# A change to a kernel

A Trainium2 kernel in Tile for eight cores. Each change is traced through the code before it is run; then its result is given, and at the end why.

## The inputs

From the reference program:

~~~python
kernel_name = 'mk_conv_attn_hybrid_d2_conv_nchw256_r2_8e67aa'
~~~

The reference program's inputs, by name, type and shape, before any split over the cores:

~~~text
x: bfloat16 [2, 128, 32, 32]
L0_conv_gn_weight: bfloat16 [128]
L0_conv_gn_bias: bfloat16 [128]
L0_conv_qkv_weight: bfloat16 [384, 128]
L0_conv_out_weight: bfloat16 [128, 128]
L0_conv_out_bias: bfloat16 [128]
L1_attn_Wk: bfloat16 [128, 128]
L1_attn_bk: bfloat16 [128]
L1_attn_Wq: bfloat16 [128, 128]
L1_attn_bq: bfloat16 [128]
L1_attn_Wv: bfloat16 [128, 128]
L1_attn_bv: bfloat16 [128]
L1_attn_Wr: bfloat16 [128, 128]
L1_attn_br: bfloat16 [128]
L1_ffn_Wr: bfloat16 [128, 8]
L1_ffn_br: bfloat16 [8]
L1_ffn_ln_g: bfloat16 [8, 128]
L1_ffn_ln_b: bfloat16 [8, 128]
L1_ffn_W1: bfloat16 [8, 128, 512]
L1_ffn_b1: bfloat16 [8, 512]
L1_ffn_W2: bfloat16 [8, 512, 128]
L1_ffn_b2: bfloat16 [8, 128]
~~~

## The kernel

This version passes the check below. Parts that the changes do not touch are left out, as marked.

~~~python
import math
import ml_dtypes
import numpy as np
import concourse.bass as bass
from concourse import mybir
AF = mybir.ActivationFunctionType
ALU = mybir.AluOpType
AX = mybir.AxisListType
BF = mybir.dt.bfloat16
F32 = mybir.dt.float32
I32 = mybir.dt.int32
RG = [list(range(8))]
EPS = 1e-5
# ... lines 14 to 16 left out
def kernel(tc, ins, outs):
    nc = tc.nc
    out = outs[0]
    PE, ACT, DVE, POOL, SP = (mybir.EngineType.PE, mybir.EngineType.Activation, mybir.EngineType.DVE,
# ... lines 21 to 25 left out
    cb = np.concatenate([eye, np.ones((128, 128), np.float32), one0, hmask], axis=1)
# ... lines 27 to 29 left out
    cfm = np.concatenate([gmask, hm4, np.full((128, 2), -0.5, np.float32), np.full((128, 1), EPS, np.float32),
                          np.full((128, 9), math.e, np.float32)], axis=1)
# ... lines 32 to 36 left out
    with (
        tc.sbuf_pool(name="const", bufs=1) as cp,
        tc.sbuf_pool(name="work", bufs=2) as wp,
        tc.psum_pool(name="psT", bufs=4) as psT,
        tc.psum_pool(name="psM", bufs=4) as psM,
    ):
        def mm_tile(shape, dt=F32):
            return psM.tile(shape, dt, name="mm", tag="mm")
        def bank(shape):
            return psT.tile(shape, F32, name="t", tag="t")
        def nosync(a, b):
            tc.add_manual_dep(a.ins, b.ins.name,
                              mybir.DependencyInfo(mybir.DependencyClass.NoSync, mybir.DependencyReason.DATA),
                              reason="engine order")
        x_sb = [cp.tile([128, 1024], BF, name=f"x{b}") for b in range(2)]
        xv = ins["x"][:].rearrange("b c h w -> b c (h w)")
        nc.sync.dma_start(out=x_sb[0][:], in_=xv[0])
        cbf = cp.tile([128, 512], BF, name="cbf_sb")
        nc.scalar.dma_start(out=cbf[:, 0:128], in_=cbf_d[:, 0:128])
        qkvw = cp.tile([128, 3, 128], BF, name="qkvw")
        nc.scalar.dma_start(out=qkvw[:], in_=ins["L0_conv_qkv_weight"][:].rearrange("(t p) c -> p t c", p=128))
        nc.scalar.preload_act_table_set("natural_log_exp_and_others")
        ident, onesb, one0b = cbf[:, 0:128], cbf[:, 128:256], cbf[:, 256:384]
        hmask3 = cbf[:, 384:512].rearrange("p (h v) -> p h v", h=8)
        rows = cp.tile([32, 128], BF, name="rows")
        nc.gpsimd.memset(rows[:], 0.0)
        row0 = cp.tile([128, 2, 128], BF, name="row0")
        nc.gpsimd.memset(row0[:], 0.0)
        cf = cp.tile([128, 144], F32, name="cf_sb")
        nc.sync.dma_start(out=cf[:], in_=cf_d[:])
        gmaskf, hm4f, mhalf, epst, etile = cf[:, 0:128], cf[:, 128:132], cf[:, 132:134], cf[:, 134:135], cf[:, 135:143]
        for i, n in enumerate(["L0_conv_gn_weight", "L0_conv_gn_bias"]):
            nc.sync.dma_start(out=rows[i : i + 1, :], in_=ins[n][:].unsqueeze(0))
        nc.sync.dma_start(out=x_sb[1][:], in_=xv[1])
        nc.sync.dma_start(out=cbf[:, 128:512], in_=cbf_d[:, 128:512])
        pid = nc.gpsimd.partition_id()
        rows2 = cp.tile([32, 128], BF, name="rows2")
        nc.gpsimd.memset(rows2[:], 0.0)
        wsm = cp.tile([128, 5, 128], BF, name="wsm")
        for i, n in enumerate(["L0_conv_out_weight", "L1_attn_Wk", "L1_attn_Wq", "L1_attn_Wv", "L1_attn_Wr"]):
            nc.sync.dma_start(out=wsm[:, i, :], in_=ins[n][:])
        nc.sync.dma_start(out=rows2[8:16, :], in_=ins["L1_ffn_ln_g"][:])
        nc.sync.dma_start(out=rows2[16:24, :], in_=ins["L1_ffn_ln_b"][:])
        w1_sb = cp.tile([128, 8, 512], BF, name="w1_sb")
        w2_sb = cp.tile([128, 8, 512], BF, name="w2_sb")
        for hf in range(2):
            nc.sync.dma_start(out=w1_sb[:, 4 * hf : 4 * hf + 4, :],
                              in_=ins["L1_ffn_W1"][4 * hf : 4 * hf + 4].rearrange("e d h -> d e h"))
        for hf in range(2):
            nc.sync.dma_start(out=w2_sb[:, 4 * hf : 4 * hf + 4, :].rearrange("p e (hc d) -> p e hc d", hc=4),
                              in_=ins["L1_ffn_W2"][4 * hf : 4 * hf + 4].rearrange("e (p hc) d -> p e hc d", hc=4))
        xo = cp.tile([128, 2, 128], BF, name="xo")
        def own(b):
            nc.gpsimd.tensor_copy(
                out=xo[:, b, :].unsqueeze(2),
                in_=x_sb[b][:].rearrange("p (d j) -> p d j", j=8)[:, :, bass.ds(pid, 1)])
        own(0)
        nc.gpsimd.dma_start(out=row0[0:1, 0, :], in_=ins["L0_conv_out_bias"][:].unsqueeze(0))
        own(1)
        nc.gpsimd.dma_start(out=row0[0:1, 1, :], in_=ins["L1_attn_bq"][:].unsqueeze(0))
        for i, n in enumerate(["L1_attn_br", "L1_attn_bv"]):
            nc.gpsimd.dma_start(out=rows2[i : i + 1, :], in_=ins[n][:].unsqueeze(0))
        esl = cp.tile([128, 2, 128], BF, name="esl")
        nc.gpsimd.dma_start(out=esl[:].rearrange("p e t -> p (e t)"), in_=esel_d[:])
        b1_sb = cp.tile([128, 512], BF, name="b1_sb")
        for g in range(4):
            nc.gpsimd.dma_start(out=b1_sb[32 * g : 32 * g + 8, :], in_=ins["L1_ffn_b1"][:])
        wr_sb = cp.tile([128, 8], BF, name="wr_sb")
        nc.gpsimd.dma_start(out=wr_sb[:], in_=ins["L1_ffn_Wr"][:])
        fbr = cp.tile([128, 8], BF, name="fbr")
        nc.gpsimd.dma_start(out=fbr[:], in_=ins["L1_ffn_br"][:].unsqueeze(0).broadcast_to([128, 8]))
        b2_sb = cp.tile([8, 128], BF, name="b2_sb")
        nc.gpsimd.dma_start(out=b2_sb[:], in_=ins["L1_ffn_b2"][:])
        ez = [cp.tile([128, 4, 2, 48], BF, name=f"ez{b}") for b in range(2)]
        va = [cp.tile([128, 8, 17], BF, name=f"va{b}") for b in range(2)]
        for b in range(2):
            nc.gpsimd.memset(ez[b][:], 0.0)
            nc.gpsimd.memset(va[b][:, :, 16:17], 1.0)
        identf = cp.tile([128, 128], F32, name="identf")
        nc.gpsimd.tensor_copy(out=identf[:], in_=ident)
# ... lines 117 to 183 stand in the diff
                    kt = 4 * i + t
# ... lines 185 to 207 stand in the diff
                                 start=(kt == 0 and h == 0), stop=(kt == 7 and h == 3))
        def normalise(po, on):
# ... lines 210 to 241 stand in the diff
            nc.vector.memset(mpad[:], 0.0)
# ... lines 243 to 249 stand in the diff
            nc.vector.tensor_tensor(out=mpad[:, :, 0:1], in0=mh[:, :, 0:1], in1=mh[:, :, 1:2], op=ALU.min)
            pm = mm_tile([128, 128], BF)
            nc.tensor.transpose(pm[:], mpad[:].rearrange("p h i -> p (h i)"), ident)
            mT = wp.tile([128, 128], BF, name="mT", bufs=1)
            nc.vector.tensor_copy(out=mT[:], in_=pm[:])
# ... lines 255 to 261 stand in the diff
                    for j in range(4):
                        kt = 4 * i + j
                        nc.tensor.matmul(t[:, j, :], lhsT=k[32 * h : 32 * h + 32, 128 * kt : 128 * kt + 128],
                                         rhs=q[32 * h : 32 * h + 32, :], start=False, stop=(j == 3))
                    nc.scalar.activation(out=pt_sb[:, 4 * i : 4 * i + 4, h, :], in_=t[:], func=AF.Exp)
            po = mm_tile([128, 4, 33])
            for h in range(4):
                pv_mm(po, pt_sb, v, h, range(8))
            normalise(po, on)
        def rstd(b, dst, var, act):
            if act:
                nc.scalar.activation(out=dst, in_=var, func=AF.Ln, bias=epst)
                nc.scalar.activation(out=dst, in_=dst, func=AF.Exp, scale=-0.5)
# ... lines 275 to 309 stand in the diff
            nc.vector.tensor_scalar(out=dg[:], in0=ident, scalar1=nm[:, 0:1], scalar2=None, op0=ALU.mult)
            nc.tensor.matmul(pkq[:, 0, :], lhsT=onesb, rhs=dg[:], start=False, stop=True)
# ... lines 312 to 317 stand in the diff
            pc = mm_tile([128, 17])
            for s in range(2):
                for qd in range(4):
# ... lines 321 to 327 stand in the diff
                (recv,) = cc.sems
# ... lines 329 to 360 stand in the diff
            nc.vector.tensor_reduce(out=cs[:].unsqueeze(2), in_=cw[:].rearrange("p s v -> p v s"), axis=AX.X, op=ALU.add)
            rz = wp.tile([128, 1], F32, name="rz")
            nc.vector.reciprocal(rz[:], cs[:, 16:17])
# ... lines 364 to 373 stand in the diff
            nc.vector.tensor_add(out=t2[:], in0=po2[:], in1=t1[:])
            st = wp.tile([128, 6], F32, name="st2")
            nc.vector.bn_stats(st[:], t2[:])
            mv = wp.tile([128, 2], F32, name="mv2")
            nc.vector.bn_aggr(mv[:], st[:])
            ve = wp.tile([128, 2], F32, name="ve2")
            nc.vector.tensor_scalar(out=ve[:, 0:1], in0=mv[:, 1:2], scalar1=1.0 + EPS, scalar2=EPS * EPS, op0=ALU.mult, op1=ALU.add)
            nc.vector.tensor_scalar(out=ve[:, 1:2], in0=mv[:, 1:2], scalar1=1.0, scalar2=EPS, op0=ALU.mult, op1=ALU.add)
# ... lines 382 to 406 stand in the diff
            nc.vector.tensor_add(out=L[:], in0=pl[:], in1=fbr[:])
            top = wp.tile([128, 8], F32, name="top")
            nc.vector.max(top[:], L[:])
            nb = wp.tile([128, 1], F32, name="nb")
            nc.vector.tensor_scalar(out=nb[:], in0=top[:, 0:1], scalar1=top[:, 1:2], scalar2=-0.5, op0=ALU.add, op1=ALU.mult)
# ... lines 412 to 470 stand in the diff
            with tc.collective(replica_groups=RG, shared_outs=[allx[:]], sems=1) as cc:
# ... lines 472 to 533 stand in the diff
~~~

## The check

Each version is built for the chip and then run in the instruction-level simulator with its race detector on. The run must end, and the outputs must be finite and agree with the reference within bounds. A version can fail by a data race, a semaphore race, a deadlock, NaN or inf, wrong values, a read of memory that it has not written, or a refusal by the build. The simulator fills memory that was never written with NaN and refuses most reads of bytes that still belong to an earlier tile. Tile gives a tile its slot at its first write; tiles of one tag take their slots in the order in which the code first writes them, while other ready work may be reordered; a deadlock over slots is found when the kernel is built. The race detector takes semaphore waits and drains, with what follows from them, as order. Queue order serves between TensorE's matmuls and transposes, except in the row-tile case below; on another engine it does not order a compute instruction's write after an earlier compute instruction's read, whatever the distance. It also counts as data races, when nothing orders them, two engines on one PSUM bank and 32-partition quadrant, reads included; two matmuls from different row tiles of one tiling mode into one bank and quadrant; and two Pool instructions in which different Q7 cores both read or both write the same 16 partitions, the cores being counted from each operand's start partition. A wait on an engine's compute instruction covers its earlier compute instructions. Most reads of SBUF or PSUM bytes last written under another tensor's name are refused, padding included.

## Change 1, to the kernel above

~~~diff
--- before.py
+++ after.py
@@ -117,67 +117,79 @@
         wrf = cp.tile([128, 8], F32, name="wrf")
         nc.gpsimd.tensor_copy(out=wrf[:], in_=wr_sb[:])
         wqkvT = cp.tile([128, 3, 128], BF, name="wqkvT")
-        pt = mm_tile([128, 3, 128], BF)
-        for t in range(3):
-            nc.tensor.transpose(pt[:, t, :], qkvw[:, t, :], ident)
-        nc.scalar.activation(
-            out=wqkvT[:].rearrange("c t (n i) -> c n t i", n=4),
-            in_=pt[:].rearrange("c t p -> c (t p)").rearrange("c (n t i) -> c n t i", n=4, t=3),
-            func=AF.Copy)
         cols = cp.tile([128, 32], F32, name="cols")
-        pt = mm_tile([128, 32], BF)
-        nc.tensor.transpose(pt[:], rows[:], ident[0:32, 0:32])
-        nc.vector.tensor_copy(out=cols[:], in_=pt[:])
         gbb = cp.tile([128, 1], BF, name="gbb")
-        nc.vector.tensor_copy(out=gbb[:], in_=cols[:, 1:2])
-        pt = mm_tile([128, 2])
-        nc.tensor.matmul(pt[:, 0:1], lhsT=wqkvT[:, 0, :], rhs=gbb[:], start=True, stop=True)
-        nc.tensor.matmul(pt[:, 1:2], lhsT=wqkvT[:, 2, :], rhs=gbb[:], start=True, stop=True)
         beta = cp.tile([128, 2], F32, name="beta")
-        nc.vector.tensor_copy(out=beta[:], in_=pt[:])
+        def s_w1():
+            pt = mm_tile([128, 3, 128], BF)
+            for t in range(3):
+                nc.tensor.transpose(pt[:, t, :], qkvw[:, t, :], ident)
+            nc.scalar.activation(
+                out=wqkvT[:].rearrange("c t (n i) -> c n t i", n=4),
+                in_=pt[:].rearrange("c t p -> c (t p)").rearrange("c (n t i) -> c n t i", n=4, t=3),
+                func=AF.Copy)
+            yield
+            pt = mm_tile([128, 32], BF)
+            nc.tensor.transpose(pt[:], rows[:], ident[0:32, 0:32])
+            nc.vector.tensor_copy(out=cols[:], in_=pt[:])
+            nc.vector.tensor_copy(out=gbb[:], in_=cols[:, 1:2])
+            yield
+            pt = mm_tile([128, 2])
+            nc.tensor.matmul(pt[:, 0:1], lhsT=wqkvT[:, 0, :], rhs=gbb[:], start=True, stop=True)
+            nc.tensor.matmul(pt[:, 1:2], lhsT=wqkvT[:, 2, :], rhs=gbb[:], start=True, stop=True)
+            nc.vector.tensor_copy(out=beta[:], in_=pt[:])
+            yield
         INV = 1.0 / math.sqrt(128.0)
-        K, V, Q, FLAG = [None] * 2, [None] * 2, [None] * 2, [None] * 2
-        def gn(b):
+        K, V, Q, XN, FLAG, ON, T1, PKQ, ALLP, QT, R2 = ([None, None] for _ in range(11))
+        PT = [cp.tile([128, 8, 4, 128], BF, name=f"pT{b}") for b in range(2)]
+        def s_gn(b):
             st = wp.tile([128, 2, 6], F32, name="gst")
-            for i in range(2):
-                nc.vector.bn_stats(st[:, i, :], x_sb[b][:, 512 * i : 512 * i + 512])
             mv = wp.tile([128, 2], F32, name="gmv")
+            nc.vector.bn_stats(st[:, 0, :], x_sb[b][:, 0:512])
+            if b == 1:
+                yield
+            nc.vector.bn_stats(st[:, 1, :], x_sb[b][:, 512:1024])
             nc.vector.bn_aggr(mv[:], st[:])
             nc.vector.scalar_tensor_tensor(out=mv[:, 1:2], in0=mv[:, 0:1], scalar=mv[:, 0:1], in1=mv[:, 1:2],
                                            op0=ALU.mult, op1=ALU.add)
+            yield
             pg = mm_tile([128, 2])
             nc.tensor.matmul(pg[:], lhsT=gmaskf, rhs=mv[:], start=True, stop=True)
+            yield
             gs = wp.tile([128, 4], F32, name="gs")
             nc.vector.tensor_copy(out=gs[:, 0:2], in_=pg[:])
             nc.vector.scalar_tensor_tensor(out=gs[:, 2:3], in0=gs[:, 0:1], scalar=gs[:, 0:1], in1=gs[:, 1:2],
                                            op0=ALU.mult, op1=ALU.subtract)
-            nc.scalar.activation(out=gs[:, 3:4], in_=gs[:, 2:3], func=AF.Ln, scale=-1.0, bias=epst)
-            nc.scalar.activation(out=gs[:, 3:4], in_=gs[:, 3:4], func=AF.Exp, scale=-0.5)
+            if b == 0:
+                nc.scalar.activation(out=gs[:, 3:4], in_=gs[:, 2:3], func=AF.Ln, scale=-1.0, bias=epst)
+                nc.scalar.activation(out=gs[:, 3:4], in_=gs[:, 3:4], func=AF.Exp, scale=-0.5)
+            else:
+                nc.gpsimd.tensor_scalar(out=gs[:, 3:4], in0=gs[:, 2:3], scalar1=-1.0, scalar2=EPS, op0=ALU.mult, op1=ALU.add)
+                nc.gpsimd.tensor_tensor(out=gs[:, 3:4], in0=gs[:, 3:4], in1=mhalf[:, 0:1], op=ALU.pow)
+            yield
             nc.vector.tensor_mul(out=gs[:, 3:4], in0=gs[:, 3:4], in1=cols[:, 0:1])
             xno = wp.tile([128, 128], BF, name="xno")
             xn = wp.tile([128, 1024], BF, name="xn")
-            for o, i in ((xn[:, 0:512], x_sb[b][:, 0:512]), (xno[:], xo[:, b, :]), (xn[:, 512:1024], x_sb[b][:, 512:1024])):
-                nc.vector.tensor_scalar(out=o, in0=i, scalar1=gs[:, 0:1], scalar2=gs[:, 3:4], op0=ALU.subtract, op1=ALU.mult)
-            return xn, xno
-        def qkv(b, xn, xno):
             q = wp.tile([128, 128], BF, name="q")
             k = wp.tile([128, 1024], BF, name="k")
             v = wp.tile([128, 8, 4, 33], BF, name="v")
             nc.gpsimd.memset(v[:, :, :, 32:33], 1.0)
-            for i in range(2):
-                pk = mm_tile([128, 512])
-                nc.tensor.matmul(pk[:], lhsT=wqkvT[:, 1, :], rhs=xn[:, 512 * i : 512 * i + 512], start=True, stop=True)
-                if b == 0 and i == 0:
-                    nc.scalar.activation(out=k[:, 512 * i : 512 * i + 512], in_=pk[:], func=AF.Copy)
-                else:
-                    nc.vector.tensor_copy(out=k[:, 512 * i : 512 * i + 512], in_=pk[:])
-                if i == 0:
-                    pq = mm_tile([128, 128])
-                    nc.tensor.matmul(pq[:], lhsT=wqkvT[:, 0, :], rhs=xno[:], start=True, stop=True)
-                    nc.vector.tensor_scalar(out=q[:], in0=pq[:], scalar1=beta[:, 0:1], scalar2=INV, op0=ALU.add, op1=ALU.mult)
-            K[b], V[b], Q[b] = k, v, q
-        def vproj(b, xn):
-            v = V[b]
+            K[b], V[b], Q[b], XN[b] = k, v, q, xn
+            ps = []
+            for o, i, w in ((xn[:, 0:512], x_sb[b][:, 0:512], 1), (xno[:], xo[:, b, :], 0), (xn[:, 512:1024], x_sb[b][:, 512:1024], 1)):
+                nc.vector.tensor_scalar(out=o, in0=i, scalar1=gs[:, 0:1], scalar2=gs[:, 3:4], op0=ALU.subtract, op1=ALU.mult)
+                p = mm_tile([128, 512 if w else 128])
+                nc.tensor.matmul(p[:], lhsT=wqkvT[:, w, :], rhs=o, start=True, stop=True)
+                ps.append(p)
+            nc.scalar.activation(out=k[:, 0:512], in_=ps[0][:], func=AF.Copy)
+            nc.vector.tensor_scalar(out=q[:], in0=ps[1][:], scalar1=beta[:, 0:1], scalar2=INV, op0=ALU.add, op1=ALU.mult)
+            if b == 0:
+                nc.scalar.activation(out=k[:, 512:1024], in_=ps[2][:], func=AF.Copy)
+            else:
+                nc.vector.tensor_copy(out=k[:, 512:1024], in_=ps[2][:])
+            yield
+        def s_v(b):
+            xn, v = XN[b], V[b]
             for i in range(2):
                 pv = mm_tile([128, 4, 128])
                 for t in range(4):
@@ -185,23 +197,44 @@
                     nc.tensor.matmul(pv[:, t, :], lhsT=xn[:, 128 * kt : 128 * kt + 128], rhs=wqkvT[:, 2, :],
                                      start=True, stop=True)
                 o, a = v[:, 4 * i : 4 * i + 4, :, 0:32], pv[:].rearrange("p t (h d) -> p t h d", h=4)
-                if i == 0:
+                if b == 0 and i == 0:
                     nc.scalar.activation(out=o, in_=a, func=AF.Copy)
                 else:
                     nc.vector.tensor_copy(out=o, in_=a)
-        def flag(b):
-            mq = wp.tile([128, 2], F32, name="mq")
+                yield
+        def s_flag(b):
+            mq = wp.tile([128, 3], F32, name="mq")
+            nc.vector.tensor_reduce(out=mq[:, 1:2], in_=K[b][:, 0:512], axis=AX.X, op=ALU.max, apply_absolute_value=True)
+            yield
+            nc.vector.tensor_reduce(out=mq[:, 2:3], in_=K[b][:, 512:1024], axis=AX.X, op=ALU.max, apply_absolute_value=True)
             nc.vector.tensor_reduce(out=mq[:, 0:1], in_=Q[b][:], axis=AX.X, op=ALU.max, apply_absolute_value=True)
-            nc.vector.tensor_reduce(out=mq[:, 1:2], in_=K[b][:], axis=AX.X, op=ALU.max, apply_absolute_value=True)
+            nc.vector.tensor_tensor(out=mq[:, 1:2], in0=mq[:, 1:2], in1=mq[:, 2:3], op=ALU.max)
             mp = wp.tile([128, 1], F32, name="mp")
             nc.vector.tensor_mul(out=mp[:], in0=mq[:, 0:1], in1=mq[:, 1:2])
+            yield
             pf = mm_tile([1, 4])
             nc.tensor.matmul(pf[:], lhsT=mp[:], rhs=hm4f, start=True, stop=True)
+            yield
             mx = wp.tile([1, 1], F32, name="mx")
             nc.vector.tensor_reduce(out=mx[:], in_=pf[:], axis=AX.X, op=ALU.max)
             fl = cp.tile([1, 1], I32, name=f"fl{b}")
             nc.vector.tensor_scalar(out=fl[:], in0=mx[:], scalar1=SAFE, scalar2=None, op0=ALU.is_gt)
-            FLAG[b] = nc.values_load(fl[:], engines=(PE, ACT, DVE))
+            FLAG[b] = fl
+            yield
+        def s_t(b):
+            k, q = K[b], Q[b]
+            for i in range(2):
+                for pr in range(2):
+                    ts = [bank([128, 4, 128]) for _ in range(2)]
+                    for j in range(4):
+                        kt = 4 * i + j
+                        for hh in range(2):
+                            h = 2 * pr + hh
+                            nc.tensor.matmul(ts[hh][:, j, :], lhsT=k[32 * h : 32 * h + 32, 128 * kt : 128 * kt + 128],
+                                             rhs=q[32 * h : 32 * h + 32, :], start=True, stop=True)
+                    for hh in range(2):
+                        nc.scalar.activation(out=PT[b][:, 4 * i : 4 * i + 4, 2 * pr + hh, :], in_=ts[hh][:], func=AF.Exp)
+                    yield
         def pv_mm(po, pt_sb, v, h, kts):
             for kt in kts:
                 nc.tensor.matmul(po[:, h, :], lhsT=pt_sb[:, kt, h, :], rhs=v[:, kt, h, :],
@@ -210,32 +243,20 @@
             rc = wp.tile([128, 4], F32, name="rc")
             nc.vector.reciprocal(rc[:].unsqueeze(2), po[:, :, 32:33])
             nc.vector.tensor_tensor(out=on[:], in0=po[:, :, 0:32], in1=rc[:].unsqueeze(2).broadcast_to([128, 4, 32]), op=ALU.mult)
-        def attn(b):
-            k, v, q = K[b], V[b], Q[b]
-            pt_sb = wp.tile([128, 8, 4, 128], BF, name="pT")
-            steps = [(pr, i) for i in range(2) for pr in range(2)]
-            for n, (pr, i) in enumerate(steps):
-                ts = [bank([128, 4, 128]) for _ in range(2)]
-                for j in range(4):
-                    kt = 4 * i + j
-                    for hh in range(2):
-                        h = 2 * pr + hh
-                        nc.tensor.matmul(ts[hh][:, j, :], lhsT=k[32 * h : 32 * h + 32, 128 * kt : 128 * kt + 128],
-                                         rhs=q[32 * h : 32 * h + 32, :], start=True, stop=True)
-                for hh in range(2):
-                    nc.scalar.activation(out=pt_sb[:, 4 * i : 4 * i + 4, 2 * pr + hh, :], in_=ts[hh][:], func=AF.Exp)
-            return pt_sb
-        def attn_pv(b, pt_sb):
-            v = V[b]
+        def s_pv(b):
             po = mm_tile([128, 4, 33])
-            for pr, i in [(pr, i) for i in range(2) for pr in range(2)]:
-                for hh in range(2):
-                    pv_mm(po, pt_sb, v, 2 * pr + hh, range(4 * i, 4 * i + 4))
+            for i in range(2):
+                for h in range(4):
+                    pv_mm(po, PT[b], V[b], h, range(4 * i, 4 * i + 4))
+                yield
             on = wp.tile([128, 4, 32], BF, name="on")
             normalise(po, on)
-            with tc.If(FLAG[b] > 0):
+            ON[b] = on
+            yield
+            fl = nc.values_load(FLAG[b][:], engines=(PE, ACT, DVE))
+            with tc.If(fl > 0):
                 attn_safe(b, on)
-            return on
+            yield
         def attn_safe(b, on):
             k, v, q = K[b], V[b], Q[b]
             mpad = wp.tile([128, 4, 32], BF, name="mpad", bufs=1)
@@ -243,7 +264,7 @@
             mh = wp.tile([128, 4, 2], F32, name="mh", bufs=1)
             for h in range(4):
                 for i in range(2):
-                    s = bank([128, 512])
+                    s = mm_tile([128, 512])
                     nc.tensor.matmul(s[:], lhsT=q[32 * h : 32 * h + 32, :], rhs=k[32 * h : 32 * h + 32, 512 * i : 512 * i + 512],
                                      start=True, stop=True)
                     nc.vector.tensor_reduce(out=mh[:, h, i : i + 1], in_=s[:], axis=AX.X, op=ALU.max, negate=True)
@@ -255,7 +276,7 @@
             pt_sb = wp.tile([128, 8, 4, 128], BF, name="pT2", bufs=1)
             for h in range(4):
                 for i in range(2):
-                    t = bank([128, 4, 128])
+                    t = mm_tile([128, 4, 128])
                     nc.tensor.matmul(t[:], lhsT=onesb[32 * h : 32 * h + 1, :],
                                      rhs=mT[32 * h : 32 * h + 1, :].unsqueeze(1).broadcast_to([1, 4, 128]),
                                      start=True, stop=False)
@@ -275,35 +296,83 @@
             else:
                 nc.vector.tensor_scalar(out=dst, in0=var, scalar1=EPS, scalar2=None, op0=ALU.add)
                 nc.gpsimd.tensor_tensor(out=dst, in0=dst, in1=mhalf[:, 0:1], op=ALU.pow)
-        def proj(b, on):
+        wsmT = cp.tile([128, 5, 128], BF, name="wsmT")
+        cols2 = cp.tile([128, 32], F32, name="cols2")
+        bvb = cp.tile([128, 1], BF, name="bvb")
+        dconst = cp.tile([128, 1], F32, name="dconst")
+        gd = cp.tile([128, 8], F32, name="gd")
+        M = cp.tile([128, 8, 128], BF, name="M")
+        wt = cp.tile([128, 8, 512], BF, name="wt")
+        woT, wkT, wrT = wsmT[:, 0, :], wsmT[:, 1, :], wsmT[:, 4, :]
+        wkqvT = wsmT[:, 1:4, :]
+        def s_w2():
+            pt = mm_tile([128, 5, 128], BF)
+            for t in range(5):
+                nc.tensor.transpose(pt[:, t, :], wsm[:, t, :], ident)
+            nc.vector.tensor_copy(out=wsmT[:], in_=pt[:])
+            yield
+            pt = mm_tile([128, 32], BF)
+            nc.tensor.transpose(pt[:], rows2[:], ident[0:32, 0:32])
+            nc.vector.tensor_copy(out=cols2[:], in_=pt[:])
+            nc.vector.tensor_copy(out=bvb[:], in_=cols2[:, 1:2])
+            nc.gpsimd.tensor_tensor(out=gd[:], in0=cols2[:, 16:24], in1=cols2[:, 8:16], op=ALU.subtract)
+            nc.gpsimd.tensor_scalar(out=gd[:], in0=gd[:], scalar1=1.0 / 128, scalar2=1.0, op0=ALU.mult, op1=ALU.mult)
+            for e in range(8):
+                nc.gpsimd.tensor_scalar(out=M[:, e, :], in0=ident, scalar1=cols2[:, 8 + e : 9 + e], scalar2=gd[:, e : e + 1],
+                                        op0=ALU.mult, op1=ALU.add)
+            yield
+            pt = mm_tile([128, 1])
+            nc.tensor.matmul(pt[:], lhsT=wrT, rhs=bvb[:], start=True, stop=True)
+            nc.vector.tensor_add(out=dconst[:], in0=pt[:], in1=cols2[:, 0:1])
+            yield
+        def s_wf():
+            for r in range(2):
+                pw = [bank([128, 512]) for _ in range(4)]
+                for g in range(4):
+                    nc.tensor.matmul(pw[g][:], lhsT=esl[32 * g : 32 * g + 8, r, :], rhs=b1_sb[32 * g : 32 * g + 8, :],
+                                     start=True, stop=False)
+                yield
+                for g in range(4):
+                    e = 4 * r + g
+                    nc.tensor.matmul(pw[g][:], lhsT=M[:, e, :], rhs=w1_sb[:, e, :], start=False, stop=True)
+                    nc.scalar.activation(out=wt[:, e, :], in_=pw[g][:], func=AF.Copy)
+                    yield
+        def s_chain(b):
             pot = mm_tile([128, 128], BF)
-            nc.tensor.transpose(pot[:], on[:].rearrange("p h d -> p (h d)"), ident)
-            oT = wp.tile([128, 128], BF, name="oT")
-            nc.vector.tensor_scalar(out=oT[:], in0=pot[:], scalar1=beta[:, 1:2], scalar2=None, op0=ALU.add)
+            nc.tensor.transpose(pot[:], ON[b][:].rearrange("p h d -> p (h d)"), ident)
             p1 = mm_tile([128, 128])
             nc.tensor.matmul(p1[:], lhsT=xo[:, b, :], rhs=ident, start=True, stop=False)
             nc.tensor.matmul(p1[:], lhsT=one0b, rhs=row0[:, 0, :], start=False, stop=False)
+            oT = wp.tile([128, 128], BF, name="oT")
+            nc.vector.tensor_scalar(out=oT[:], in0=pot[:], scalar1=beta[:, 1:2], scalar2=None, op0=ALU.add)
+            yield
             nc.tensor.matmul(p1[:], lhsT=oT[:], rhs=woT, start=False, stop=True)
             st = wp.tile([128, 6], F32, name="st1")
             nc.vector.bn_stats(st[:], p1[:])
             mv = wp.tile([128, 2], F32, name="mv1")
             nc.vector.bn_aggr(mv[:], st[:])
             rs = wp.tile([128, 1], F32, name="rs1")
-            rstd(b, rs[:], mv[:, 1:2], b == 1)
+            t1 = wp.tile([128, 128], F32, name="t1")
+            T1[b] = t1
+            if b == 1:
+                nc.scalar.activation(out=rs[:], in_=mv[:, 1:2], func=AF.Ln, bias=epst)
+                nc.scalar.activation(out=rs[:], in_=rs[:], func=AF.Exp, scale=-0.5)
+            else:
+                nc.vector.tensor_scalar(out=rs[:], in0=mv[:, 1:2], scalar1=EPS, scalar2=None, op0=ALU.add)
+                nc.gpsimd.tensor_tensor(out=rs[:], in0=rs[:], in1=mhalf[:, 0:1], op=ALU.pow)
+                nc.vector.tensor_scalar(out=t1[:], in0=p1[:], scalar1=dconst[:, 0:1], scalar2=None, op0=ALU.add)
+            yield
             tn = wp.tile([128, 128], BF, name="tn")
             nc.vector.tensor_scalar(out=tn[:], in0=p1[:], scalar1=mv[:, 0:1], scalar2=rs[:, 0:1], op0=ALU.subtract, op1=ALU.mult)
-            t1 = wp.tile([128, 128], F32, name="t1")
-            if b == 0:
-                nc.vector.tensor_scalar(out=t1[:], in0=p1[:], scalar1=dconst[:, 0:1], scalar2=None, op0=ALU.add)
-            else:
+            if b == 1:
                 nc.scalar.activation(out=t1[:], in_=p1[:], func=AF.Identity, bias=dconst[:, 0:1])
-            return t1, tn
-        def lin_a(b, tn):
+            yield
             pkT = mm_tile([128, 128])
             nc.tensor.matmul(pkT[:], lhsT=wkT, rhs=tn[:], start=True, stop=True)
             pkq = mm_tile([128, 3, 128])
             nc.tensor.matmul(pkq[:], lhsT=tn[:], rhs=wkqvT, start=True, stop=False)
             nc.tensor.matmul(pkq[:, 1, :], lhsT=one0b, rhs=row0[:, 1, :], start=False, stop=False)
+            PKQ[b] = pkq
             nm = wp.tile([128, 1], BF, name="nm")
             nc.vector.tensor_reduce(out=nm[:], in_=pkT[:], axis=AX.X, op=ALU.max, negate=True)
             dg = wp.tile([128, 128], BF, name="dg")
@@ -312,6 +381,7 @@
             pay = wp.tile([128, 18], F32, name="pay")
             nc.vector.tensor_copy(out=va[b][:, :, 0:16], in_=pkq[:, 2, :].rearrange("p (h v) -> p h v", h=8))
             nc.vector.tensor_copy(out=pay[:, 17:18], in_=nm[:])
+            yield
             nc.scalar.activation(out=ez[b][:, :, :, 0:16],
                                  in_=pkq[:, 0, :].rearrange("p (q s i) -> p q s i", q=4, s=2), func=AF.Exp)
             ezf = ez[b][:].rearrange("p q s i -> p (q s i)")
@@ -321,7 +391,8 @@
                     nc.tensor.matmul(pc[32 * qd : 32 * qd + 32, :], lhsT=ezf[:, 96 * qd + 32 * s : 96 * qd + 32 * s + 32],
                                      rhs=va[b][:, 2 * qd + s, :], start=(s == 0), stop=(s == 1))
             nc.vector.tensor_copy(out=pay[:, 0:17], in_=pc[:])
-            return pkq, pay
+            ALLP[b] = xchg(pay)
+            yield
         def xchg(pay):
             allp = wp.tile([128, 8, 18], F32, name="allp")
             with tc.collective(replica_groups=RG, shared_outs=[allp[:]], sems=1) as cc:
@@ -329,32 +400,38 @@
                 cc.remote_dma_broadcast_einops(allp[:], pay[:], remote_sem=recv, repeat="R p f -> S p R f")
                 cc.wait_inc(recv, 16, acquire=[allp[:]])
             return allp
-        def qsoft(b, pkq):
+        def s_q(b):
+            pkq = PKQ[b]
             qm = wp.tile([128, 8], F32, name="qm")
             q3 = pkq[:, 1, :].rearrange("p (h c) -> p h c", h=8)
             nc.vector.tensor_reduce(out=qm[:].unsqueeze(2), in_=q3, axis=AX.X, op=ALU.max)
             qe = wp.tile([128, 8, 16], F32, name="qe")
             nc.vector.tensor_tensor(out=qe[:], in0=q3, in1=qm[:].unsqueeze(2).broadcast_to([128, 8, 16]), op=ALU.subtract)
-            ex = nc.scalar.activation(out=qe[:], in_=qe[:], func=AF.Exp)
+            nc.scalar.activation(out=qe[:], in_=qe[:], func=AF.Exp)
+            yield
             qs = wp.tile([128, 8], F32, name="qs")
             nc.vector.tensor_reduce(out=qs[:].unsqueeze(2), in_=qe[:], axis=AX.X, op=ALU.add)
             nc.vector.reciprocal(qs[:], qs[:])
             qn = wp.tile([128, 8, 16], BF, name="qn")
             nc.vector.tensor_tensor(out=qn[:], in0=qe[:], in1=qs[:].unsqueeze(2).broadcast_to([128, 8, 16]), op=ALU.mult)
+            yield
             pqt = mm_tile([128, 128], BF)
             nc.tensor.transpose(pqt[:], qn[:].rearrange("p h c -> p (h c)"), ident)
             qT = wp.tile([128, 128], BF, name="qT")
             nc.vector.tensor_copy(out=qT[:], in_=pqt[:])
-            return qT, ex
-        def lin_b(b, allp, qT, t1):
+            QT[b] = qT
+            yield
+        def s_b(b):
+            allp, qT, t1 = ALLP[b], QT[b], T1[b]
             nM = wp.tile([128, 1], F32, name="nM")
             nc.vector.tensor_reduce(out=nM[:], in_=allp[:, :, 17], axis=AX.X, op=ALU.min)
             w = wp.tile([128, 8], F32, name="w")
+            nc.vector.tensor_scalar(out=w[:], in0=allp[:, :, 17], scalar1=-1.0, scalar2=nM[:, 0:1], op0=ALU.mult, op1=ALU.add)
             if b == 0:
-                nc.scalar.activation(out=w[:], in_=allp[:, :, 17], func=AF.Exp, scale=-1.0, bias=nM[:, 0:1])
+                nc.scalar.activation(out=w[:], in_=w[:], func=AF.Exp)
             else:
-                nc.vector.tensor_scalar(out=w[:], in0=allp[:, :, 17], scalar1=-1.0, scalar2=nM[:, 0:1], op0=ALU.mult, op1=ALU.add)
                 nc.gpsimd.tensor_tensor(out=w[:], in0=etile, in1=w[:], op=ALU.pow)
+            yield
             cw = wp.tile([128, 8, 17], F32, name="cw")
             nc.vector.tensor_tensor(out=cw[:], in0=allp[:, :, 0:17], in1=w[:].unsqueeze(2).broadcast_to([128, 8, 17]), op=ALU.mult)
             cs = wp.tile([128, 17], F32, name="cs")
@@ -364,10 +441,12 @@
             cblk = wp.tile([128, 8, 16], BF, name="cblk")
             nc.vector.scalar_tensor_tensor(out=cblk[:], in0=cs[:, 0:16].unsqueeze(1).broadcast_to([128, 8, 16]), scalar=rz[:, 0:1],
                                            in1=hmask3, op0=ALU.mult, op1=ALU.mult)
+            yield
             pa = mm_tile([128, 128])
             nc.tensor.matmul(pa[:], lhsT=cblk[:].rearrange("p h v -> p (h v)"), rhs=qT[:], start=True, stop=True)
             a_sb = wp.tile([128, 128], BF, name="a_sb")
             nc.vector.tensor_copy(out=a_sb[:], in_=pa[:])
+            yield
             po2 = mm_tile([128, 128])
             nc.tensor.matmul(po2[:], lhsT=wrT, rhs=a_sb[:], start=True, stop=True)
             t2 = wp.tile([128, 128], F32, name="t2")
@@ -382,25 +461,28 @@
             sc = wp.tile([128, 2], F32, name="sc2")
             if b == 0:
                 nc.scalar.activation(out=sc[:], in_=ve[:], func=AF.Ln)
-                lx = nc.scalar.activation(out=sc[:], in_=sc[:], func=AF.Exp, scale=-0.5)
+                nc.scalar.activation(out=sc[:], in_=sc[:], func=AF.Exp, scale=-0.5)
             else:
                 nc.gpsimd.tensor_tensor(out=sc[:, 0:1], in0=ve[:, 0:1], in1=mhalf[:, 0:1], op=ALU.pow)
                 nc.gpsimd.tensor_tensor(out=sc[:, 1:2], in0=ve[:, 1:2], in1=mhalf[:, 0:1], op=ALU.pow)
-                lx = None
+            yield
             xf = wp.tile([128, 128], BF, name="xf")
             nc.vector.tensor_scalar(out=xf[:], in0=t2[:], scalar1=mv[:, 0:1], scalar2=sc[:, 0:1], op0=ALU.subtract, op1=ALU.mult)
             pxt = mm_tile([128, 128], BF)
             nc.tensor.transpose(pxt[:], xf[:], ident)
+            u = wp.tile([128, 128], F32, name="u")
+            nc.vector.tensor_scalar(out=u[:], in0=t2[:], scalar1=mv[:, 0:1], scalar2=sc[:, 1:2], op0=ALU.subtract, op1=ALU.mult)
             xT = wp.tile([128, 128], BF, name="xT")
             nc.vector.tensor_scalar(out=xT[:], in0=pxt[:], scalar1=1.0, scalar2=None, op0=ALU.add)
-            return t2, mv, sc, xT, lx
-        def router(b, t2, mv, sc, first_gelu_after):
-            u = wp.tile([128, 128], F32, name="u")
-            nc.vector.tensor_scalar(out=u[:], in0=t2[:], scalar1=mv[:, 0:1], scalar2=sc[:, 1:2], op0=ALU.subtract, op1=ALU.mult)
+            R2[b] = [t2, u, xT, None, None]
+            yield
+        def s_r(b):
+            t2, u = R2[b][:2]
             put = mm_tile([128, 128])
             nc.tensor.transpose(put[:], u[:], identf[:])
             uT = wp.tile([128, 128], F32, name="uT")
             nc.vector.tensor_copy(out=uT[:], in_=put[:])
+            yield
             pl = mm_tile([128, 8])
             nc.tensor.matmul(pl[:], lhsT=uT[:], rhs=wrf[:], start=True, stop=True)
             L = wp.tile([128, 8], F32, name="L")
@@ -412,59 +494,52 @@
             mk = wp.tile([128, 8], F32, name="mk")
             nc.vector.tensor_scalar(out=mk[:], in0=L[:], scalar1=top[:, 1:2], scalar2=0.5, op0=ALU.is_ge, op1=ALU.mult)
             th = wp.tile([128, 8], F32, name="th")
-            ti = nc.scalar.activation(out=th[:], in_=L[:], func=AF.Tanh, bias=nb[:, 0:1])
-            for d in first_gelu_after:
-                nosync(ti, d)
+            nc.scalar.activation(out=th[:], in_=L[:], func=AF.Tanh, bias=nb[:, 0:1])
+            yield
             g = wp.tile([128, 8], F32, name="g")
             nc.vector.scalar_tensor_tensor(out=g[:], in0=th[:], scalar=1.0, in1=mk[:], op0=ALU.add, op1=ALU.mult)
+            R2[b][3] = g
             pgt = mm_tile([8, 128])
             nc.tensor.transpose(pgt[:], g[:], identf[:])
             gT = wp.tile([8, 128], BF, name="gT")
             nc.vector.tensor_copy(out=gT[:], in_=pgt[:])
+            yield
             pb = mm_tile([128, 128])
             nc.tensor.matmul(pb[:], lhsT=gT[:], rhs=b2_sb[:], start=True, stop=True)
             acc = wp.tile([128, 128], F32, name="acc")
             nc.vector.tensor_add(out=acc[:], in0=pb[:], in1=t2[:])
-            return g, acc
-        wt = cp.tile([128, 8, 512], BF, name="wt")
-        M = cp.tile([128, 8, 128], BF, name="M")
-        def wfold(r):
-            pw = [bank([128, 512]) for _ in range(4)]
-            for g in range(4):
-                nc.tensor.matmul(pw[g][:], lhsT=esl[32 * g : 32 * g + 8, r, :], rhs=b1_sb[32 * g : 32 * g + 8, :],
-                                 start=True, stop=False)
-            for g in range(4):
-                e = 4 * r + g
-                nc.tensor.matmul(pw[g][:], lhsT=M[:, e, :], rhs=w1_sb[:, e, :], start=False, stop=True)
-                if g % 2 == 0:
-                    nc.scalar.activation(out=wt[:, e, :], in_=pw[g][:], func=AF.Copy)
-                else:
-                    nc.vector.tensor_copy(out=wt[:, e, :], in_=pw[g][:])
-        def moe(b, xT, after, gacc):
-            hbs = []
-            pys = []
+            R2[b][4] = acc
+            yield
+        HB = {}
+        def s_up(b):
+            xT = R2[b][2]
             for e in range(8):
                 ph = bank([128, 4, 128])
                 for hc in range(4):
                     nc.tensor.matmul(ph[:, hc, :], lhsT=wt[:, e, :].rearrange("c (p hc) -> c hc p", hc=4)[:, hc, :], rhs=xT[:],
                                      start=True, stop=True)
-                hb = wp.tile([128, 4, 128], BF, name="hb", bufs=4)
-                gi = nc.scalar.activation(out=hb[:], in_=ph[:], func=AF.Gelu)
-                for d in after:
-                    nosync(gi, d)
-                if e == 0:
-                    g, acc = gacc()
+                hb = wp.tile([128, 4, 128], BF, name="hb", bufs=6)
+                nc.scalar.activation(out=hb[:], in_=ph[:], func=AF.Gelu)
+                HB[b, e] = hb
+                yield
+        OB = [None, None]
+        def s_dn(b):
+            for e in range(8):
+                g, acc = R2[b][3:5]
                 py = mm_tile([128, 128])
                 for hc in range(4):
-                    nc.tensor.matmul(py[:], lhsT=hb[:, hc, :], rhs=w2_sb[:, e, 128 * hc : 128 * hc + 128],
+                    nc.tensor.matmul(py[:], lhsT=HB[b, e][:, hc, :], rhs=w2_sb[:, e, 128 * hc : 128 * hc + 128],
                                      start=(hc == 0), stop=(hc == 3))
                 if e < 7:
                     nc.vector.scalar_tensor_tensor(out=acc[:], in0=py[:], scalar=g[:, e : e + 1], in1=acc[:], op0=ALU.mult, op1=ALU.add)
                 else:
                     ob = wp.tile([128, 128], BF, name="ob")
                     nc.vector.scalar_tensor_tensor(out=ob[:], in0=py[:], scalar=g[:, e : e + 1], in1=acc[:], op0=ALU.mult, op1=ALU.add)
+                    OB[b] = ob
+                yield
+        def s_out(b):
             pf = mm_tile([128, 128], BF)
-            nc.tensor.transpose(pf[:], ob[:], ident)
+            nc.tensor.transpose(pf[:], OB[b][:], ident)
             fin = wp.tile([128, 128], BF, name="fin")
             nc.vector.tensor_copy(out=fin[:], in_=pf[:])
             allx = wp.tile([128, 8, 128], BF, name="allx")
@@ -472,62 +547,35 @@
                 (recv,) = cc.sems
                 cc.remote_dma_broadcast_einops(allx[:], fin[:], remote_sem=recv, repeat="R p f -> S p R f")
                 cc.wait_inc(recv, 16, acquire=[allx[:]])
+            yield
             fo = wp.tile([128, 128, 8], BF, name="fo")
             od = out[b].rearrange("c h w -> c (h w)")
-            nc.vector.tensor_copy(out=fo[:, 0:64, :].rearrange("p d j -> p j d"), in_=allx[:, :, 0:64])
-            nc.scalar.activation(out=fo[:, 64:128, :].rearrange("p d j -> p j d"), in_=allx[:, :, 64:128], func=AF.Copy)
-            for i, eng in enumerate((nc.sync, nc.scalar)):
-                eng.dma_start(out=od[:, 512 * i : 512 * i + 512], in_=fo[:, 64 * i : 64 * i + 64, :].rearrange("p d j -> p (d j)"))
-        n0 = gn(0)
-        qkv(0, *n0)
-        pt0 = attn(0)
-        n1 = gn(1)
-        qkv(1, *n1)
-        vproj(0, n0[0])
-        flag(0)
-        wsmT = cp.tile([128, 5, 128], BF, name="wsmT")
-        pt = mm_tile([128, 5, 128], BF)
-        for t in range(5):
-            nc.tensor.transpose(pt[:, t, :], wsm[:, t, :], ident)
-        nc.vector.tensor_copy(out=wsmT[:], in_=pt[:])
-        woT, wkT, wrT = wsmT[:, 0, :], wsmT[:, 1, :], wsmT[:, 4, :]
-        wkqvT = wsmT[:, 1:4, :]
-        cols2 = cp.tile([128, 32], F32, name="cols2")
-        pt = mm_tile([128, 32], BF)
-        nc.tensor.transpose(pt[:], rows2[:], ident[0:32, 0:32])
-        nc.vector.tensor_copy(out=cols2[:], in_=pt[:])
-        bvb = cp.tile([128, 1], BF, name="bvb")
-        nc.vector.tensor_copy(out=bvb[:], in_=cols2[:, 1:2])
-        dconst = cp.tile([128, 1], F32, name="dconst")
-        pt = mm_tile([128, 1])
-        nc.tensor.matmul(pt[:], lhsT=wrT, rhs=bvb[:], start=True, stop=True)
-        nc.vector.tensor_add(out=dconst[:], in0=pt[:], in1=cols2[:, 0:1])
-        gd = cp.tile([128, 8], F32, name="gd")
-        nc.gpsimd.tensor_tensor(out=gd[:], in0=cols2[:, 16:24], in1=cols2[:, 8:16], op=ALU.subtract)
-        nc.gpsimd.tensor_scalar(out=gd[:], in0=gd[:], scalar1=1.0 / 128, scalar2=1.0, op0=ALU.mult, op1=ALU.mult)
-        for e in range(8):
-            nc.gpsimd.tensor_scalar(out=M[:, e, :], in0=ident, scalar1=cols2[:, 8 + e : 9 + e], scalar2=gd[:, e : e + 1],
-                                    op0=ALU.mult, op1=ALU.add)
-        on0 = attn_pv(0, pt0)
-        t10, tn0 = proj(0, on0)
-        pkq0, pay0 = lin_a(0, tn0)
-        allp0 = xchg(pay0)
-        pt1 = attn(1)
-        vproj(1, n1[0])
-        flag(1)
-        qT0, ex0 = qsoft(0, pkq0)
-        on1 = attn_pv(1, pt1)
-        t11, tn1 = proj(1, on1)
-        pkq1, pay1 = lin_a(1, tn1)
-        allp1 = xchg(pay1)
-        qT1, ex1 = qsoft(1, pkq1)
-        t20, mv0, sc0, xT0, lx0 = lin_b(0, allp0, qT0, t10)
-        pre = nc.scalar.preload_act_table_set("gelu_and_others")
-        nosync(pre, ex1)
-        nosync(pre, lx0)
-        t21, mv1, sc1, xT1, _ = lin_b(1, allp1, qT1, t11)
-        for r in range(2):
-            wfold(r)
-        after = [pre]
-        moe(0, xT0, after, lambda: router(0, t20, mv0, sc0, after))
-        moe(1, xT1, after, lambda: router(1, t21, mv1, sc1, after))
+            for i in range(2):
+                o, a = fo[:, 64 * i : 64 * i + 64, :].rearrange("p d j -> p j d"), allx[:, :, 64 * i : 64 * i + 64]
+                if i == 0 or b == 0:
+                    nc.vector.tensor_copy(out=o, in_=a)
+                else:
+                    nc.scalar.activation(out=o, in_=a, func=AF.Copy)
+                nc.sync.dma_start(out=od[:, 512 * i : 512 * i + 512], in_=fo[:, 64 * i : 64 * i + 64, :].rearrange("p d j -> p (d j)"))
+            yield
+        live = {}
+        def go(*names):
+            for n in names:
+                n, _, c = n.partition("*")
+                if n not in live:
+                    f, a = n.rstrip("01"), n[len(n.rstrip("01")):]
+                    live[n] = globals_[f](int(a)) if a else globals_[f]()
+                for _ in range(int(c or 1)):
+                    next(live[n], None)
+        globals_ = dict(gn=s_gn, w=s_w1, v=s_v, fl=s_flag, t=s_t, pv=s_pv, ww=s_w2, wf=s_wf, ch=s_chain, q=s_q, b=s_b,
+                        r=s_r, up=s_up, dn=s_dn, out=s_out)
+        with tc.manual_schedule(engines={PE, ACT, DVE}):
+            go("w", "gn0", "w", "gn0", "w", "gn0", "gn1", "gn0")
+            go("v0", "t0", "gn1", "v0", "t0", "gn1", "gn1", "t0", "fl0", "t0", "gn1", "pv0", "fl0", "t1", "ww", "fl0", "fl0", "t1")
+            go("pv0", "pv0", "pv0", "ch0", "v1", "ww", "ch0", "t1", "ww", "v1", "ch0", "fl1", "ch0", "fl1*3", "t1", "ch0", "pv1", "q0")
+            go("pv1*3", "wf", "ch1", "q0", "ch1", "q0", "wf", "ch1", "wf", "ch1", "wf", "ch1", "wf", "q1", "b0", "wf", "q1", "b0", "q1", "b0", "wf")
+            go("b0*2", "wf", "b0", "wf", "wf", "r0")
+            nc.scalar.preload_act_table_set("gelu_and_others")
+            go("wf", "b1", "up0", "r0", "up0", "b1", "r0", "up0", "r0", "dn0", "b1", "up0", "dn0", "b1", "up0", "dn0", "b1", "up0", "dn0", "b1")
+            go("up0", "dn0", "r1", "up0", "dn0", "r1", "up1", "dn0", "r1", "up1", "dn0", "r1", "up1")
+            go("dn1", "up1", "out0", "dn1", "up1", "dn1", "up1", "dn1", "up1", "dn1", "up1", "dn1", "dn1", "dn1", "out1", "out0", "out1")
~~~

### Trace

1. The diff, hunk by hunk.
 - 117-183: weight setup becomes `s_w1`; group norm and qkv become `s_gn`; `v` becomes `s_v`. New `PT` tiles (bufs 1). Up to three "mm" PSUM tiles are live at once; batch 1's rstd moves to Pool.
 - 185-207: `s_flag` widens `mq` to 3 columns and splits the reduce; `s_t` uses "t" banks.
 - 210-243: `s_pv` keeps `po` across a yield; `values_load` moves beside `tc.If`.
 - 264, 276: `attn_safe` takes its banks from "mm".
 - 275-312: `s_w2` writes `wsmT`, `cols2`, `bvb`, `gd`, `M`, `dconst`; `s_wf` holds four "t" banks across yields; `s_chain` replaces `proj` and `lin_a`.
 - 321-412: `s_q`, `s_b` and `s_r` hold results in lists; batch 0's `w` gets a separate subtract.
 - 470-533: `s_up`, `s_dn` with `hb` at 6 slots; `s_out`; then `go(...)` under `tc.manual_schedule(engines={PE, ACT, DVE})`.

2. How `go` advances: each name resumes its generator once per mention, or c times for "*c". The key for "ww" is "ww", separate from "w"; "ch0" strips to "ch" with argument 0. Instructions are therefore traced in the order of the strings.

3. Opening string. w(1), gn0(1), w(2), gn0(2), w(3), gn0(3), gn1(1), gn0(4). `wqkvT`, `cols` and `beta` are all written before gn0(4) reads them. "mm" occupancy: `pg` is freed by the copy into `gs` in gn0(3), then gn0(4) takes three tiles, which its own copies free. At most three of four slots are used, so no slot cycle arises here.

4. Is batch 1's Pool rstd right? `gs[:,2]` holds mean squared minus the second moment, i.e. -var. Times -1.0 plus EPS gives var + EPS; `ALU.pow` with -0.5 gives the rstd. Both operands lie in SBUF, which Pool may touch. The value agrees with batch 0's Ln/Exp path.

5. Second string. v0(1), t0(1), gn1(2), v0(2), t0(2), gn1(3), gn1(4), t0(3), fl0(1), t0(4), gn1(5), pv0(1), fl0(2), t1(1), ww(1), fl0(3), fl0(4), t1(2). Each `s_t` step takes two "t" banks and frees them by its two Exps. Could row tiles meet in one bank? `ts[hh]` gets only head h = 2*pr + hh in a step, so each bank sees one row tile, and a later tile in that slot follows the Exp that released it. After gn1(5) frees its three "mm" tiles, `po` is the only one held. ww has run once: that is the block ending in `nc.vector.tensor_copy(out=wsmT[:], in_=pt[:])`.

6. Third string, start. pv0(2), pv0(3), pv0(4): `po` is read by `normalise` before the `tc.If`, and FLAG[0] was set in fl0(4). No "mm" tile is held across the If, and `attn_safe` frees its `s` and `t` as it goes. Then ch0(1), v1(1), ww(2), ch0(2), t1(3), ww(3), v1(2), ch0(3).

7. What does ch0(2) read? Step 1 of `s_chain` ends after `oT`. Step 2 runs the `woT` matmul, `bn_stats`, `bn_aggr`, and for b == 0 the branch ending
 `nc.vector.tensor_scalar(out=t1[:], in0=p1[:], scalar1=dconst[:, 0:1], scalar2=None, op0=ALU.add)`, before its yield. `woT` comes from ww(1) and `beta` from w(3), so those are written. `dconst` needs a writer.

8. Who writes `dconst`? Only `nc.vector.tensor_add(out=dconst[:], in0=pt[:], in1=cols2[:, 0:1])`, in the third segment of `s_w2`, after two yields. ww(1) is in the second string; ww(2), the `rows2`/`cols2`/`M` block, comes just before ch0(2). ww(3) stands two entries after ch0(2): `"ww", "ch0", "t1", "ww"`. So the read is traced before the only write. In the old code the `dconst` block preceded `proj(0, on0)`.

9. Could anything cure that order? `dconst` is created in this diff as a bufs=1 "const" tile and nothing memsets it. A dependency tracker sees the later `tensor_add` as a write after the read, so it orders it behind; both instructions are also on DVE, whose order is fixed by the manual schedule. The left-out lines 14-36 lie before the pools open and cannot write this tile. The tile has no first write at that point, hence not even a slot.

10. Batch 1 for comparison: ch1(3) reads `dconst` long after ww(3). Only batch 0 is hit.

11. Remaining places, briefly. In ch0, `p1` is held from ch0(1) to ch0(3), with one transient "mm" tile each from v1(1), ww(2), ww(3), v1(2): two live. `pkq` lives from ch0(4) to q0(1) with `pf`, `pc`, `po` beside it at most one or two at a time. No cycle over "mm".

12. "t" banks: wf(1) takes four after t1(4); wf(2) to wf(5) free them; wf(6) takes four, freed by wf(7) to wf(10), and wf(10) ends the fifth string before up0(1). A full-array matmul after a 32-row one in one `pw` bank is a different tiling mode and accumulates into the same group.

13. `hb`: up0 runs at most three ahead of dn0 at the start, and about four live at the crossover to up1; six slots suffice. r0 reaches `acc` at its fourth step before dn0(1); r1 also gets four steps before dn1(1). b1's five steps end before up1(1).

14. Weighing. Slots, banks and flags close. The read of `dconst` in ch0(2) before ww(3) is certain on every schedule, since it lies in program order. The forecast is a read of memory that was never written, met either when the build traces it or when the simulator reaches it. A NaN spreading from `t1` to the output is the lesser alternative wording.

Verdict before the run: it reads memory that it has not written, or goes out of bounds (chance of passing: 3 in 100).

### Result

The version read memory that it had not written, or went out of bounds.

~~~text
concourse.bass_interp.WorkerFailure: Worker process crashed during simulation: 1 (exit code 1), 2 (exit code 1), 3 (exit code 1), 4 (exit code 1), 5 (exit code 1), 6 (exit code 1), 7 (exit code 1), 8 (exit code 1)
Worker 1 raised RuntimeError: Attempt to read data for sbuf tensor dconst_183 (id: 38) accessed memory that's uninitialized
(The other workers' errors are in this exception's `raised`, and on stderr.)
~~~

## Trying a fix

Steps 7 and 8 found this: worker 1's "uninitialized" tensor `dconst_183` (id 38) is `dconst`, read by batch 0's `t1` in the second "ch0", before the third "ww". A repair must trace that writer first; the `go` string sets the order of the segments.

~~~diff
--- before.py
+++ after.py
@@ -573,5 +573,5 @@
             go("w", "gn0", "w", "gn0", "w", "gn0", "gn1", "gn0")
             go("v0", "t0", "gn1", "v0", "t0", "gn1", "gn1", "t0", "fl0", "t0", "gn1", "pv0", "fl0", "t1", "ww", "fl0", "fl0", "t1")
-            go("pv0", "pv0", "pv0", "ch0", "v1", "ww", "ch0", "t1", "ww", "v1", "ch0", "fl1", "ch0", "fl1*3", "t1", "ch0", "pv1", "q0")
+            go("pv0", "pv0", "pv0", "ch0", "v1", "ww*2", "ch0", "t1", "v1", "ch0", "fl1", "ch0", "fl1*3", "t1", "ch0", "pv1", "q0")
             go("pv1*3", "wf", "ch1", "q0", "ch1", "q0", "wf", "ch1", "wf", "ch1", "wf", "ch1", "wf", "q1", "b0", "wf", "q1", "b0", "q1", "b0", "wf")
             go("b0*2", "wf", "b0", "wf", "wf", "r0")
~~~

"ww*2" writes `cols2` and `bvb`, then `dconst`, before the second "ch0" reads it; `wrT` was written by the first "ww". The moved `pt` joins `p1` and at most a few short-lived "mm" tiles whose releases all come earlier in the code, so four slots suffice. Recounting the other names finds every producer before its reader. What remains is a race or deadlock that the early crash hid. Chance of passing: 87 in 100.

The patched version passed the check.

The patched version passes, so the run confirms the cause and shows no second fault behind the crash; it was not run on a chip. The patch cures the fault: `dconst` now has its value before batch 0's `t1` is computed. It keeps every generator and gives up only the placing of the third "ww" behind the second "ch0" and the "t1" entry that follows it. No other `go` entry needs mending.

## Why change 1 failed

The deciding rule is the code's program order, together with the checker's refusal of unwritten memory. Tracked dependencies place the later write behind the read; they cannot move it in front. Before the change straight-line code protected these lines: the `dconst` block stood ahead of `proj(0, on0)`.

A chip's result would be wrong too: by the code, batch 0's `t1` would take whatever bytes lay in `dconst` instead of the bias. That was not run.

The trace in hindsight. Step 8 decided it; step 7 supplied the reader and step 10 excluded batch 1.

Two side counts are false. Step 12: "wf(10) ends the fifth string". The last entry there is "r0"; the tenth "wf" comes just before it. Step 13: "about four live at the crossover". Recounting `up` against `dn`, live `hb` tiles never exceed three; six slots still suffice.

Step 14 left open whether the build or the simulator meets the read. The result settles that the simulator does. Step 9's "not even a slot" rests on the stated slot rule, and the message does not test it.

To carry over. When setup code is split into generators resumed by a hand-written schedule, number each resume and check that the segment writing a tile is resumed before the first segment that reads it, for each batch's branch separately.
